# A change to a kernel

A Trainium2 kernel in Tile for eight cores. Each change is traced through the code before it is run; then its result is given, and at the end why.

## The inputs

From the reference program:

~~~python
kernel_name = 'mk_sandwich_d2_jaxref_r8_917bb6'
~~~

The reference program's inputs, by name, type and shape, before any split over the cores:

~~~text
L0_attn_x: bfloat16 [2, 1024, 256]
L0_attn_wq_codes: bfloat16 [256, 2048]
L0_attn_wq_scales: bfloat16 [8, 2048]
L0_attn_bq: bfloat16 [2048]
L0_attn_wk_codes: bfloat16 [256, 2048]
L0_attn_wk_scales: bfloat16 [8, 2048]
L0_attn_bk: bfloat16 [2048]
L0_attn_wv_codes: bfloat16 [256, 2048]
L0_attn_wv_scales: bfloat16 [8, 2048]
L0_attn_bv: bfloat16 [2048]
L0_attn_wo_codes: bfloat16 [2048, 256]
L0_attn_wo_scales: bfloat16 [64, 256]
L0_attn_bo: bfloat16 [256]
L0_ffn_gate_w: bfloat16 [704, 256]
L0_ffn_up_w: bfloat16 [704, 256]
L0_ffn_down_w: bfloat16 [256, 704]
L0_ffn_gate_s: bfloat16 [704]
L0_ffn_up_s: bfloat16 [704]
L0_ffn_down_s: bfloat16 [256]
L1_attn_w_attn: bfloat16 [256, 768]
L1_attn_b_attn: bfloat16 [768]
L1_attn_w_proj: bfloat16 [256, 256]
L1_attn_b_proj: bfloat16 [256]
L1_ffn_gate_w: bfloat16 [16, 256]
L1_ffn_Wg: bfloat16 [16, 256, 128]
L1_ffn_Wu: bfloat16 [16, 256, 128]
L1_ffn_Wd: bfloat16 [16, 128, 256]
L1_ffn_sWg: bfloat16 [256, 256]
L1_ffn_sWu: bfloat16 [256, 256]
L1_ffn_sWd: bfloat16 [256, 256]
~~~

## The kernel

This version passes the check below. Parts that the changes do not touch are left out, as marked.

~~~python
import math
from concourse import mybir
import concourse.bass as bass
AF = mybir.ActivationFunctionType
OP = mybir.AluOpType
BF = mybir.dt.bfloat16
F32 = mybir.dt.float32
I32 = mybir.dt.int32
ALL = ("core_a", "core_b", "hbm")
G8 = [list(range(8))]
EPS = 1e-5
def input_shard_spec():
    return {
        "L0_attn_wq_codes": (None, ALL), "L0_attn_wq_scales": (None, ALL), "L0_attn_bq": (ALL,),
        "L0_attn_wk_codes": (None, ALL), "L0_attn_wk_scales": (None, ALL), "L0_attn_bk": (ALL,),
        "L0_attn_wv_codes": (None, ALL), "L0_attn_wv_scales": (None, ALL), "L0_attn_bv": (ALL,),
    }
def kernel(tc, ins, outs):
    nc = tc.nc
    V, S, T, P, SY = nc.vector, nc.scalar, nc.tensor, nc.gpsimd, nc.sync
    x = ins["L0_attn_x"]
    out = outs[0]
    with tc.sbuf_pool(name="cst", bufs=1) as cst, tc.sbuf_pool(name="wk", bufs=2) as wk, \
            tc.sbuf_pool(name="sm", bufs=2) as sm, tc.psum_pool(name="ps", bufs=2) as ps:
        def psS(dt=F32, w=1024):
            return ps.tile([128, w], dt, name="psS", tag="S", bufs=2)
        def psW(shape, dt=F32):
            return ps.tile(shape, dt, name="psW", tag="W", bufs=2)
        def psA(shape, dt=F32):
            return ps.tile(shape, dt, name="psA", tag="A", bufs=1)
        def psB(shape, dt=F32):
            return ps.tile(shape, dt, name="psB", tag="B", bufs=1)
        turn = [0, True]
        def psF(shape, dt=F32):
            turn[0] += 1
            return psB(shape, dt) if turn[1] and turn[0] % 3 == 0 else psW(shape, dt)
        identb = cst.tile([128, 128], BF, name="identb")
        identf = cst.tile([128, 128], F32, name="identf")
        maskb = cst.tile([128, 128], BF, name="maskb")
        onesr = cst.tile([1, 128], BF, name="onesr")
        nhalf = cst.tile([128, 8], F32, name="nhalf")
        P.memset(nhalf[:], -0.5)
        P.memset(identb[:], 0.0)
        P.affine_select(out=identb[:], in_=identb[:], compare_op=OP.not_equal, fill=1.0, base=0,
                        pattern=[[-1, 128]], channel_multiplier=1)
        P.memset(onesr[:], 1.0)
        P.memset(maskb[:], 0.0)
        P.affine_select(out=maskb[:], in_=maskb[:], compare_op=OP.is_ge, fill=-1e30, base=0,
                        pattern=[[1, 128]], channel_multiplier=-1)
        xb = [cst.tile([128, 8, 256], BF, name=f"xb{b}") for b in range(2)]
# ... lines 51 to 54 left out
        def load_w(m):
            wc[m] = cst.tile([128, 2, 256], BF, name=f"wc{m}")
            scl[m] = cst.tile([128, 256], BF, name=f"scl{m}")
            SY.dma_start(out=wc[m][:], in_=ins[f"L0_attn_w{m}_codes"][:, :].rearrange("(p n) f -> p n f", p=128))
            SY.dma_start(out=scl[m][:], in_=ins[f"L0_attn_w{m}_scales"][:, :].unsqueeze(1).to_broadcast([8, 16, 256]))
        load_w("k")
        load_w("q")
        bqk = cst.tile([128, 2, 2], BF, name="bqk")
# ... lines 63 to 65 left out
        bvb = cst.tile([128, 256], BF, name="bvb")
# ... lines 67 to 70 left out
        bqkf = cst.tile([128, 2, 2], F32, name="bqkf")
        warm = psW([128, 512])
        wsrc = cst.tile([128, 512], BF, name="wsrc")
        P.memset(wsrc[:], 0.0)
        for _ in range(15):
            T.matmul(warm[:], identb[:], wsrc[:], start=True, stop=True)
        gT = cst.tile([128, 2, 704], BF, name="gT")
        uT = cst.tile([128, 2, 704], BF, name="uT")
        dT = cst.tile([128, 6, 256], BF, name="dT")
# ... lines 80 to 85 left out
        rgT = cst.tile([128, 2, 16], BF, name="rgT")
        SY.dma_start_transpose(out=rgT[:], in_=ins["L1_ffn_gate_w"][:, :])
        guc = cst.tile([128, 2, 6], BF, name="guc")
        dsb = cst.tile([128, 256], BF, name="dsb")
# ... lines 90 to 93 left out
        woc = cst.tile([128, 16, 256], BF, name="woc")
        wos = wk.tile([128, 16, 256], BF, name="wos", tag="Pt", bufs=5)
# ... lines 96 to 99 left out
        bor = cst.tile([1, 256], BF, name="bor")
        SY.dma_start(out=bor[:], in_=ins["L0_attn_bo"][:].unsqueeze(0))
        pid = SY.partition_id()
        xo = [cst.tile([128, 256], BF, name=f"xo{b}") for b in range(2)]
        for b in range(2):
            SY.dma_start(out=xo[b][:], in_=x[b, bass.ds(pid * 128, 128), :])
        wa = cst.tile([128, 2, 3, 32], BF, name="wa")
# ... lines 107 to 110 left out
        ba = cst.tile([64, 2], BF, name="ba")
# ... lines 112 to 115 left out
        bvl = cst.tile([128, 32], BF, name="bvl")
        SY.dma_start(out=bvl[:], in_=bav[2, bass.ds(pid * 32, 32)].partition_broadcast(128))
        wp = cst.tile([128, 2, 256], BF, name="wp")
        SY.dma_start(out=wp[:], in_=ins["L1_attn_w_proj"][:, :].rearrange("(n p) f -> p n f", p=128))
        bpr = cst.tile([1, 256], BF, name="bpr")
        SY.dma_start(out=bpr[:], in_=ins["L1_attn_b_proj"][:].unsqueeze(0))
        Wg = cst.tile([128, 18, 2, 128], BF, name="Wg")
        Wu = cst.tile([128, 18, 2, 128], BF, name="Wu")
        Wd = cst.tile([128, 18, 256], BF, name="Wd")
        for e0 in range(0, 16, 4):
# ... lines 126 to 137 left out
        waq = cst.tile([128, 2, 2, 64], BF, name="waq")
        baf = cst.tile([64, 2], F32, name="baf")
        rgTf = cst.tile([128, 2, 16], F32, name="rgTf")
        def wprep(m):
            V.tensor_tensor(w[m][:], wc[m][:], scl[m][:].unsqueeze(1).to_broadcast([128, 2, 256]), OP.mult)
        gsf = cst.tile([128, 6], F32, name="gsf")
        guf = cst.tile([128, 6], F32, name="guf")
        def prep_wo():
            for i in range(0, 16, 2):
                V.tensor_tensor(wo[:, i:i + 2, :], woc[:, i:i + 2, :], wos[:, i:i + 2, :], OP.mult)
                yield 0, 500, 450
        def prep_rest():
            P.tensor_scalar(gsf[:], guc[:, 0, :], 0.5, None, OP.mult)
            P.tensor_tensor(guf[:], gsf[:], guc[:, 1, :], OP.mult)
            yield 300
            for i in range(6):
                P.tensor_scalar(dT[:, i, :], dT[:, i, :], guf[:, i:i + 1], None, OP.mult)
                yield 900
                P.tensor_tensor(dT[:, i, :], dT[:, i, :], dsb[:], OP.mult)
                yield 625
        def prep_l1():
            P.memset(waq[:], 0.0)
            for h in range(2):
                P.tensor_copy(waq[:, :, :, 32 * h:32 * h + 16], wa[:, :, 0:2, 16 * h:16 * h + 16])
            yield 600
            P.tensor_copy(baf[:], ba[:])
            P.tensor_copy(rgTf[:], rgT[:])
            P.tensor_copy(identf[:], identb[:])
            yield 500
        rl0 = cst.tile([128, 2, 2, 8], F32, name="rl0")
        rl1 = cst.tile([128, 2, 8, 2], F32, name="rl1")
        def rstd_of(mv, n):
            ve = sm.tile([128, n], F32, name="ve", tag=f"ve{n}")
            V.tensor_scalar(ve[:], mv[:, :, 1], EPS, None, OP.add)
            rs = sm.tile([128, n], F32, name="rs", tag=f"rs{n}")
            P.tensor_tensor(rs[:], ve[:], nhalf[:, 0:n], OP.pow)
            return rs
        def ln_stats(src):
            st = sm.tile([128, 6], F32, name="st")
            V.bn_stats(st[:], src)
            mv = sm.tile([128, 1, 2], F32, name="mv")
            V.bn_aggr(mv[:, 0, :], st[:])
            return mv, rstd_of(mv, 1)
        def ln_apply(dst, src, mv, rs):
            V.tensor_scalar(dst, src, mv[:, 0, 0:1], rs[:, 0:1], OP.subtract, OP.mult)
        def a2a(dst, src, pat, stream, kind):
            with tc.collective(replica_groups=G8, shared_outs=[dst], sems=1, stream=stream) as cc:
                (recv,) = cc.sems
                inc = cc.remote_dma_broadcast_einops(dst, src, remote_sem=recv, **{kind: pat})
                cc.wait_inc(recv, inc, acquire=[dst])
        qT, kT, vA, xTs = {}, {}, {}, {}
        def l0_ln(b):
            early = b == 0
            xn = xb[b]
            st = sm.tile([128, 8, 6], F32, name="st8", bufs=2)
            mv = sm.tile([128, 8, 2], F32, name="mv8", bufs=2)
            nm = sm.tile([128, 8], F32, name="nm8", bufs=2)
            xT = wk.tile([128, 2, 1024], BF, name="xT")
            xTs[b] = xT
            rs = [None, None]
            def stats(hf):
                for i in range(hf * 4, hf * 4 + 4):
                    V.bn_stats(st[:, i, :], xb[b][:, i, :])
                for i in range(hf * 4, hf * 4 + 4):
                    V.bn_aggr(mv[:, i, :], st[:, i, :])
                rs[hf] = rstd_of(mv[:, hf * 4:hf * 4 + 4, :], 4)
            def norm(hf):
                r = rs[hf]
                if early:
                    V.scalar_tensor_tensor(nm[:, hf * 4:hf * 4 + 4], mv[:, hf * 4:hf * 4 + 4, 0], -1.0, r[:], OP.mult, OP.mult)
                for i in range(4):
                    ii = hf * 4 + i
                    if early and i >= 2:
                        S.activation(out=xn[:, ii, :], in_=xb[b][:, ii, :], func=AF.Identity,
                                     scale=r[:, i:i + 1], bias=nm[:, ii:ii + 1])
                    else:
                        V.tensor_scalar(xn[:, ii, :], xb[b][:, ii, :], mv[:, ii, 0:1], r[:, i:i + 1], OP.subtract, OP.mult)
            def trans(hf):
                pt = psF([128, 2, 512], BF)
                for i in range(4):
                    for c in range(2):
                        T.transpose(pt[:, c, i * 128:i * 128 + 128], xn[:, hf * 4 + i, :].rearrange("p (d n) -> p n d", n=2)[:, c, :], identb[:])
                if early:
                    S.copy(xT[:, 0, hf * 512:hf * 512 + 512], pt[:, 0, :])
                    V.tensor_copy(xT[:, 1, hf * 512:hf * 512 + 512], pt[:, 1, :])
                else:
                    V.tensor_copy(xT[:, :, hf * 512:hf * 512 + 512], pt[:])
            qT[b] = wk.tile([128, 2, 1024], BF, name="qT")
            kT[b] = wk.tile([128, 2, 1024], BF, name="kT")
            vA[b] = wk.tile([128, 8, 2, 130], BF, name="vA")
# ... lines 228 to 258 left out
        tail_pv = []
        def flush_pv():
            while tail_pv:
                tail_pv.pop(0)()
        def l0_qk(b, h, todo, act=()):
            for (m, hf) in todo:
                dst, j = (kT[b], 1) if m == "k" else (qT[b], 0)
                pm = psF([128, 512])
                for c in range(2):
                    T.matmul(pm[:], w[m][:, c, h * 128:h * 128 + 128], xTs[b][:, c, hf * 512:hf * 512 + 512],
                             start=c == 0, stop=c == 1)
                if (m, hf) in act:
                    S.activation(out=dst[:, h, hf * 512:hf * 512 + 512], in_=pm[:], func=AF.Identity,
                                 bias=bqkf[:, j, h:h + 1])
                else:
                    V.tensor_scalar(dst[:, h, hf * 512:hf * 512 + 512], pm[:], bqkf[:, j, h:h + 1], None, OP.add)
                flush_pv()
                yield 430, 300, 0 if (m, hf) in act else 700
        def l0_v(b):
            for i2 in range(4):
                pm = psF([128, 2, 256])
                for i in range(2):
                    for c in range(2):
                        T.matmul(pm[:, i, :], xTs[b][:, c, (i2 * 2 + i) * 128:(i2 * 2 + i) * 128 + 128], w["v"][:, c, :],
                                 start=c == 0, stop=c == 1)
                for i in range(2):
                    V.tensor_tensor(vA[b][:, i2 * 2 + i, :, 0:128], pm[:, i, :].rearrange("p (h d) -> p h d", h=2),
                                    bvb[:].rearrange("p (h d) -> p h d", h=2), OP.add)
                flush_pv()
                yield 430, 300, 700
        OT, OR, Pts = {}, {}, {}
        SC0 = 1.0 / math.sqrt(128.0)
        def l0_s(b, h, j):
            Pts[b, h, j] = wk.tile([128, 8, 512], BF, name="Pt", tag="Pt", bufs=5)
            for kk in range(4):
                s = psS()
                for i in range(2):
                    kt = kk * 2 + i
                    T.matmul(s[:, i * 512:i * 512 + 512], kT[b][:, h, kt * 128:kt * 128 + 128],
                             qT[b][:, h, j * 512:j * 512 + 512], start=True, stop=True)
                S.activation(out=Pts[b, h, j][:, kk * 2:kk * 2 + 2, :].rearrange("p a q -> p (a q)"), in_=s[:], func=AF.Exp, scale=SC0)
                yield 427, 904
        def l0_pv(b, h, j):
            if (h, j) == (0, 0):
                OT[b] = [wk.tile([128, 8, 128], BF, name=f"OT{hh}", bufs=1) for hh in range(2)]
            Pt = Pts[b, h, j]
            for q2 in range(2):
                bank = psF([128, 512])
                pa = bank[:, 0:260].rearrange("p (i d) -> p i d", i=2)
                pt = bank[:, 384:512].bitcast(BF).rearrange("p (i d) -> p i d", i=2)
                q0 = j * 4 + q2 * 2
                for i in range(2):
                    for kt in range(8):
                        T.matmul(pa[:, i, 0:129], Pt[:, kt, (q2 * 2 + i) * 128:(q2 * 2 + i) * 128 + 128], vA[b][:, kt, h, 0:129],
                                 start=kt == 0, stop=kt == 7)
                    if i == 0:
                        flush_pv()
                V.reciprocal(rl0[:, b, h, q0:q0 + 2], pa[:, :, 128])
                on = sm.tile([128, 2, 128], BF, name="on")
                V.tensor_tensor(on[:], pa[:, :, 0:128],
                                rl0[:, b, h, q0:q0 + 2].unsqueeze(2).to_broadcast([128, 2, 128]), OP.mult)
                def fin(pt=pt, on=on, q0=q0):
                    for i in range(2):
                        T.transpose(pt[:, i, :], on[:, i, :], identb[:])
                    V.tensor_copy(OT[b][h][:, q0:q0 + 2, :], pt)
                tail_pv.append(fin)
                yield 1010, 0, 620
        def l0_send(b, h):
            flush_pv()
            OR[b, h] = wk.tile([128, 8, 128], BF, name="OR", tag="OR", bufs=2)
            a2a(OR[b, h][:], OT[b][h][:], "R p S f -> S p R f", f"o{h}", "rearrange")
            yield 112, 2300
        x2, hR = {}, {}
        def res_ln(a, xin, dst):
            mv, rs = ln_stats(a)
            yield 0, 1600
            z = sm.tile([128, 256], F32, name="z")
            V.scalar_tensor_tensor(z[:], a, rs[:, 0:1], xin, OP.mult, OP.add)
            mv2, rs2 = ln_stats(z[:])
            yield 0, 2000
            ln_apply(dst, z[:], mv2, rs2)
            yield 0, 500
            return z, mv, rs
        def res_fix(xo_, z, mv, rs):
            mr = sm.tile([128, 1], F32, name="mr")
            V.tensor_tensor(mr[:], mv[:, 0, 0:1], rs[:, 0:1], OP.mult)
            V.tensor_scalar(xo_, z[:], mr[:, 0:1], None, OP.subtract)
        def l0_post(b):
            pa = psA([128, 256])
            T.matmul(pa[:], onesr[:], bor[:], start=True, stop=False)
            for hd in range(2):
                if hd == 1:
                    while ("send", b, 1) not in done:
                        yield 0, 300
                    yield 0, max(0, done[("send", b, 1)] - clk[0])
                for r in range(8):
                    T.matmul(pa[:], OR[b, hd][:, r, :], wo[:, 2 * r + hd, :], start=False, stop=hd == 1 and r == 7)
                yield 860, 150
            h = sm.tile([128, 256], BF, name="h")
            z, mv, rs = yield from res_ln(pa[:], xo[b][:], h[:])
            pt = psA([128, 2, 128], BF)
            for c in range(2):
                T.transpose(pt[:, c, :], h[:, c * 128:c * 128 + 128], identb[:])
            hT = sm.tile([128, 2, 128], BF, name="hT")
            V.tensor_copy(hT[:], pt[:])
            x1 = sm.tile([128, 256], F32, name="x1")
            yield 110, 450
            hh = sm.tile([128, 6, 128], BF, name="hh")
            for g3 in range(2):
                gu = psS()
                pg = gu[:, 0:384].rearrange("p (i t) -> p i t", i=3)
                pu = gu[:, 512:896].rearrange("p (i t) -> p i t", i=3)
                for (pp, W) in ((pg, gT), (pu, uT)):
                    for i in range(3):
                        it = g3 * 3 + i
                        i0 = it * 128 if it < 5 else 576
                        for c in range(2):
                            T.matmul(pp[:, i, :], W[:, c, i0:i0 + 128], hT[:, c, :], start=c == 0, stop=c == 1)
                th = sm.tile([128, 3, 128], BF, name="th")
                for i in range(3):
                    S.activation(out=th[:, i, :], in_=pg[:, i, :], func=AF.Tanh, scale=gsf[:, g3 * 3 + i:g3 * 3 + i + 1])
                if g3 == 0:
                    res_fix(x1[:], z, mv, rs)
                a = sm.tile([128, 3, 128], BF, name="a")
                V.scalar_tensor_tensor(a[:], th[:], 1.0, pg, OP.add, OP.mult)
                V.tensor_tensor(hh[:, g3 * 3:g3 * 3 + 3, :], pu, a[:], OP.mult)
                yield 670, 1300 if g3 else -10000, 1000, 760
            while "rest" not in done:
                yield 0, 300
            pa = psA([128, 256])
            for it in range(6):
                lo = 0 if it < 5 else 64
                T.matmul(pa[:], hh[lo:128, it, :], dT[lo:128, it, :], start=it == 0, stop=it == 5)
            yield 640, 150
            h = sm.tile([128, 256], BF, name="h")
            z, mv, rs = yield from res_ln(pa[:], x1[:], h[:])
            pt = psA([128, 2, 128], BF)
            for c in range(2):
                T.transpose(pt[:, c, :], h[:, c * 128:c * 128 + 128], identb[:])
            hT = sm.tile([128, 2, 128], BF, name="hTs")
            V.tensor_copy(hT[:], pt[:])
            x2[b] = wk.tile([128, 256], F32, name="x2")
            hR[b] = wk.tile([128, 8, 256], BF, name="hR", tag="R8", bufs=2)
            a2a(hR[b][:], hT[:].rearrange("p c t -> p (c t)"), "R p f -> S p R f", "h", "repeat")
            res_fix(x2[b][:], z, mv, rs)
            yield 110, 3300
        yR, q1, k1, v1, P1 = {}, {}, {}, {}, {}
        def l1_qkv(b):
            q = q1[b] = wk.tile([64, 1024], BF, name="q1", tag="qT")
            k = k1[b] = wk.tile([64, 1024], BF, name="k1", tag="kT")
            v = v1[b] = wk.tile([128, 8, 2, 18], BF, name="v1")
            P.memset(v[:, :, :, 16:17], 1.0)
            hv = hR[b][:].rearrange("p r (c t) -> p r c t", c=2)
            for hf in range(2):
                for (dst, j) in ((k, 1), (q, 0)):
                    pm = psW([64, 512])
                    for c in range(2):
                        T.matmul(pm[:], waq[:, c, j, :], hv[:, hf * 4:hf * 4 + 4, c, :], start=c == 0, stop=c == 1)
                    if j == 0:
                        S.activation(out=dst[:, hf * 512:hf * 512 + 512], in_=pm[:], func=AF.Identity, bias=baf[:, j:j + 1])
                    else:
                        V.tensor_scalar(dst[:, hf * 512:hf * 512 + 512], pm[:], baf[:, j:j + 1], None, OP.add)
                    yield 430, 300, 0 if j == 0 else 700
                pv = psW([128, 4, 32])
                for r in range(4):
                    for c in range(2):
                        T.matmul(pv[:, r, :], hv[:, hf * 4 + r, c, :], wa[:, c, 2, :], start=c == 0, stop=c == 1)
                V.tensor_tensor(v[:, hf * 4:hf * 4 + 4, :, 0:16], pv[:].rearrange("p r (h d) -> p r h d", h=2),
                                bvl[:].rearrange("p (h d) -> p h d", h=2).unsqueeze(1).to_broadcast([128, 4, 2, 16]), OP.add)
                yield 250, 250
        def l1_s(b, j):
            P1[b, j] = [wk.tile([128, 4, 2, 512], BF, name="P1", tag="Pt", bufs=5) for _ in range(j + 1)]
            for kt in range(4 * j + 4):
                q0 = max(0, kt * 128 - j * 512)
                wd = 512 - q0
                diag = kt >= 4 * j
                s = psS()
                for h in range(2):
                    if diag:
                        T.matmul(s[:, h * 512:h * 512 + 128], identb[:], maskb[:], start=True, stop=False)
                cuts = [(0, 128, False), (128, wd, True)] if diag else [(0, wd, True)]
                for (a0, a1, st) in cuts:
                    if a0 < a1:
                        for h in range(2):
                            T.matmul(s[:, h * 512 + a0:h * 512 + a1], k1[b][32 * h:32 * h + 16, kt * 128:kt * 128 + 128],
                                     q1[b][32 * h:32 * h + 16, j * 512 + q0 + a0:j * 512 + q0 + a1], start=st, stop=True,
                                     tile_position=(32 * h, 0))
                S.activation(out=P1[b, j][kt // 4][:, kt % 4, :, q0:512], in_=s[:].rearrange("p (h q) -> p h q", h=2)[:, :, 0:wd],
                             func=AF.Exp, scale=0.25)
                yield 100 + wd * 0.5, 70 + wd * 1.67
        yS = {}
        def l1_pv(b, j):
            if j == 0:
                yS[b] = wk.tile([128, 8, 2, 16], BF, name="y")
            pa = psW([128, 4, 2, 18])
            for q in range(4):
                qt = 4 * j + q
                for h in range(2):
                    for kt in range(qt + 1):
                        T.matmul(pa[:, q, h, 0:17], P1[b, j][kt // 4][:, kt % 4, h, q * 128:q * 128 + 128], v1[b][:, kt, h, 0:17],
                                 start=kt == 0, stop=kt == qt)
            V.reciprocal(rl1[:, b, 4 * j:4 * j + 4, :], pa[:, :, :, 16])
            V.tensor_tensor(yS[b][:, 4 * j:4 * j + 4, :, :], pa[:, :, :, 0:16],
                            rl1[:, b, 4 * j:4 * j + 4, :].unsqueeze(3).to_broadcast([128, 4, 2, 16]), OP.mult)
            if j == 1:
                yR[b] = wk.tile([128, 8, 32], BF, name="yR")
                a2a(yR[b][:], yS[b][:].rearrange("p s h d -> p s (h d)"), "R p S f -> S p R f", "y", "rearrange")
            yield (1600 if j else 700), (2300 if j else 0)
        def l1_post(b):
# ... lines 468 to 474 left out
            yT = sm.tile([128, 2, 128], BF, name="yT")
# ... lines 476 to 481 left out
            x3 = sm.tile([128, 256], F32, name="x3")
            h = sm.tile([128, 256], F32, name="hf", bufs=1)
# ... lines 484 to 488 left out
            hT = sm.tile([128, 2, 128], BF, name="hTm")
            V.tensor_copy(hT[:], pt[:])
            hTf = sm.tile([128, 2, 128], F32, name="hTf")
            S.copy(hTf[:], pt[:])
            yield 500, 450
            hh = sm.tile([128, 18, 128], BF, name="hm", bufs=2)
            def group(e0):
                n = 2 if e0 == 16 else 4
                gu = psS()
                pg = gu[:, 0:n * 128].rearrange("p (e t) -> p e t", e=n)
                pu = gu[:, 512:512 + n * 128].rearrange("p (e t) -> p e t", e=n)
                for (pp, W) in ((pg, Wg), (pu, Wu)):
                    for i in range(n):
                        for c in range(2):
                            T.matmul(pp[:, i, :], W[:, e0 + i, c, :], hT[:, c, :], start=c == 0, stop=c == 1)
                a = sm.tile([128, 4, 128], BF, name="am")
                if last:
                    S.activation(out=a[:, 0:n, :], in_=pg, func=AF.Silu)
                    uc = sm.tile([128, 4, 128], BF, name="thm")
                    S.copy(uc[:, 0:n, :], pu)
                    V.tensor_tensor(hh[:, e0:e0 + n, :], uc[:, 0:n, :], a[:, 0:n, :], OP.mult)
                else:
                    th = sm.tile([128, 4, 128], BF, name="thm")
                    S.activation(out=th[:, 0:n, :], in_=pg, func=AF.Tanh, scale=0.5)
                    V.scalar_tensor_tensor(a[:, 0:n, :], th[:, 0:n, :], 1.0, pg, OP.add, OP.mult)
                    V.tensor_tensor(hh[:, e0:e0 + n, :], pu, a[:, 0:n, :], OP.mult)
            pr = bank([128, 16])
            for c in range(2):
                T.matmul(pr[:], hTf[:, c, :], rgTf[:, c, :], start=c == 0, stop=c == 1)
            sg = sm.tile([128, 16], F32, name="sg")
            S.activation(out=sg[:], in_=pr[:], func=AF.Tanh, scale=0.5)
            group(0)
            res_fix(x3[:], z, mv, rs)
            yield 1100, 300, 1400, 1080
            V.tensor_scalar(sg[:], sg[:], 1.0, 0.5, OP.add, OP.mult)
            m8 = sm.tile([128, 8], F32, name="m8")
            V.max(m8[:], sg[:])
            rp = sm.tile([128, 16], F32, name="rp")
            V.match_replace(rp[:], m8[:], sg[:], 0.0)
            ck = sm.tile([128, 16], F32, name="ck")
            V.tensor_tensor(ck[:], sg[:], rp[:], OP.subtract)
            den = sm.tile([128, 1], F32, name="den")
            V.tensor_reduce(den[:], m8[:], mybir.AxisListType.X, OP.add)
            V.tensor_scalar(den[:], den[:], 1e-6, None, OP.add)
            rd = sm.tile([128, 1], F32, name="rd")
            V.reciprocal(rd[:], den[:])
            cb = sm.tile([128, 16], F32, name="cb")
            V.tensor_scalar(cb[:], ck[:], rd[:, 0:1], 2.5 if last else 1.25, OP.mult, OP.mult)
            group(4)
            yield 900, 900, 2500, 1000
            pt = bank([16, 128])
            T.transpose(pt[:], cb[:], identf[:])
            cT = sm.tile([16, 128], BF, name="cT")
            V.tensor_copy(cT[:], pt[:])
            group(8)
            yield 1000, 300, 1200, 1000
            cB = sm.tile([128, 16, 128], BF, name="cB", bufs=1)
            for e4 in range(4):
                pc = psW([128, 4, 128])
                for i in range(4):
                    T.matmul(pc[:, i, :], identb[0:16, e4 * 4 + i:e4 * 4 + i + 1].to_broadcast([16, 128]), cT[:], start=True, stop=True)
                if e4 % 2:
                    S.copy(cB[:, e4 * 4:e4 * 4 + 4, :], pc[:])
                else:
                    V.tensor_copy(cB[:, e4 * 4:e4 * 4 + 4, :], pc[:])
                if e4 % 2:
                    flush_pv()
                    yield 460, 300, 600
            group(12)
            yield 900, 300, 1200, 1000
            for e0 in (0, 4):
                V.tensor_tensor(hh[:, e0:e0 + 4, :], hh[:, e0:e0 + 4, :], cB[:, e0:e0 + 4, :], OP.mult)
            group(16)
            if not last:
                V.tensor_scalar(hh[:, 16:18, :], hh[:, 16:18, :], 0.5, None, OP.mult)
            yield 450, 300, 1200, 600
            for e0 in (8, 12):
                V.tensor_tensor(hh[:, e0:e0 + 4, :], hh[:, e0:e0 + 4, :], cB[:, e0:e0 + 4, :], OP.mult)
            yield 0, 100, 600
            pa = bank([128, 256])
            order = list(range(8)) + [16, 17] + list(range(8, 16))
            for j, e in enumerate(order):
                T.matmul(pa[:], hh[:, e, :], Wd[:, e, :], start=j == 0, stop=j == 17)
                if j == 9:
                    yield 1000, 0
            yield 900, 150
            mv, rs = ln_stats(pa[:])
            yield 0, 1500
            t = sm.tile([128, 256], F32, name="t")
            ln_apply(t[:], pa[:], mv, rs)
            xf = wk.tile([128, 256], BF, name="xf")
            V.tensor_tensor(xf[:], t[:], x3[:], OP.add)
            xR = wk.tile([128, 8, 256], BF, name="xR", tag="R8", bufs=2)
            a2a(xR[:], xf[:], "R p f -> S p R f", "x", "repeat")
            SY.dma_start(out=out[b, :, :].rearrange("(r p) f -> p r f", p=128), in_=xR[:])
            yield 0, 0
        def silu_table():
            d = sm.tile([128, 1], F32, name="dsilu")
            S.activation(out=d[:], in_=nhalf[:, 0:1], func=AF.Silu)
            yield 0, 0
        E = mybir.EngineType
        KQ = [("k", 0), ("q", 0), ("k", 1), ("q", 1)]
        AQ = (("q", 0), ("q", 1), ("k", 1))
        SLOW = 1.23
        queues = {
            "A": [("ln1", [], lambda: l0_ln(1)), ("post0", [("send", 0, 0), "wo"], lambda: l0_post(0)),
                  ("post1", [("send", 1, 0)], lambda: l0_post(1))],
            "W": [("wo", ["pv000"], prep_wo)],
            "B": [("l1post0", ["l1pv01"], lambda: l1_post(0))],
            "C": [("silu", ["l1s11"], silu_table), ("l1post1", ["l1pv11"], lambda: l1_post(1))],
            "main": [("s000", [], lambda: l0_s(0, 0, 0)), ("s001", ["q00"], lambda: l0_s(0, 0, 1)),
                     ("s010", ["k01", "q01"], lambda: l0_s(0, 1, 0)), ("s011", ["q01b"], lambda: l0_s(0, 1, 1)),
                     ("s100", ["qk10k", "q10"], lambda: l0_s(1, 0, 0)), ("s101", ["q10b"], lambda: l0_s(1, 0, 1)),
                     ("s110", ["k11", "q11"], lambda: l0_s(1, 1, 0)), ("s111", ["q11b"], lambda: l0_s(1, 1, 1))],
            "main2": [("l1s00", ["l1qkv0"], lambda: l1_s(0, 0)), ("l1s01", [], lambda: l1_s(0, 1)),
                      ("l1s10", ["l1qkv1"], lambda: l1_s(1, 0)), ("l1s11", [], lambda: l1_s(1, 1))],
            "fill": [("q00", [], lambda: l0_qk(0, 0, KQ[3:], AQ)), ("k01", [], lambda: l0_qk(0, 1, KQ[0:3:2], AQ)),
                     ("q01", [], lambda: l0_qk(0, 1, KQ[1:2], AQ)),
                     ("v0", [], lambda: l0_v(0)), ("q01b", [], lambda: l0_qk(0, 1, KQ[3:], AQ)),
                     ("pv000", ["s000", "v0"], lambda: l0_pv(0, 0, 0)),
                     ("pv001", ["s001"], lambda: l0_pv(0, 0, 1)), (("send", 0, 0), ["pv001"], lambda: l0_send(0, 0)),
                     ("pv010", ["s010"], lambda: l0_pv(0, 1, 0)),
                     ("qk10k", ["ln1"], lambda: l0_qk(1, 0, KQ[0:3:2], AQ)),
                     ("pv011", ["s011"], lambda: l0_pv(0, 1, 1)), (("send", 0, 1), ["pv011"], lambda: l0_send(0, 1)),
                     ("q10", ["ln1"], lambda: l0_qk(1, 0, KQ[1:2], AQ)),
                     ("q10b", ["ln1"], lambda: l0_qk(1, 0, KQ[3:], AQ)),
                     ("k11", [], lambda: l0_qk(1, 1, KQ[0:3:2], AQ)), ("q11", [], lambda: l0_qk(1, 1, KQ[1:2], AQ)),
                     ("v1", [], lambda: l0_v(1)),
                     ("pv100", ["s100", "v1"], lambda: l0_pv(1, 0, 0)), ("q11b", [], lambda: l0_qk(1, 1, KQ[3:], AQ)),
                     ("pv101", ["s101"], lambda: l0_pv(1, 0, 1)), (("send", 1, 0), ["pv101"], lambda: l0_send(1, 0)),
                     ("pv110", ["s110"], lambda: l0_pv(1, 1, 0)),
                     ("pv111", ["s111"], lambda: l0_pv(1, 1, 1)), (("send", 1, 1), ["pv111"], lambda: l0_send(1, 1)),
                     ("l1qkv0", ["post0"], lambda: l1_qkv(0)), ("l1pv00", ["l1s00"], lambda: l1_pv(0, 0)),
                     ("l1pv01", ["l1s01"], lambda: l1_pv(0, 1)), ("l1qkv1", ["post1"], lambda: l1_qkv(1)),
                     ("l1pv10", ["l1s10"], lambda: l1_pv(1, 0)), ("l1pv11", ["l1s11"], lambda: l1_pv(1, 1))],
            "prep": [("rest", ["ln1"], prep_rest), ("l1w", [], prep_l1)],
        }
        tiles = {"s" + k: ("pv" + k, 1) for k in ("000", "001", "010", "011", "100", "101", "110", "111")}
        tiles.update({"l1s" + k: ("l1pv" + k, 1 + int(k[1])) for k in ("00", "01", "10", "11")})
        taken = ["wo"]
        done = {}
        clk = [0.0]
        live = {}
        dve = [0.0]
        act = [0.0, 0.0]
        def ready_at(q, k=0):
            if k >= len(queues[q]):
                return None
            name, deps, make = queues[q][k]
            if name in live:
                return live[name][1]
            if any(d not in done for d in deps):
                return None
            if name in tiles:
                for i in range(len(taken) - 5, len(taken) - 5 + tiles[name][1]):
                    if i >= 0 and taken[i] not in done:
                        return None
            return max([0.0] + [done[d] for d in deps])
        def emit(q, k=0):
            name, deps, make = queues[q][k]
            if name not in live:
                live[name] = [make(), 0.0]
                if name in tiles:
                    taken.extend([tiles[name][0]] * tiles[name][1])
            try:
                r = next(live[name][0])
            except StopIteration:
                done[name] = live[name][1]
                queues[q].pop(k)
                return
            if q == "prep":
                live[name][1] = max(live[name][1], clk[0]) + r
                return
            cost, lat = r[0], r[1]
            print("EM", int(clk[0]), q, name, r, "dve", int(dve[0]), "act", int(act[0]))
            if len(r) > 2:
                dve[0] = max(dve[0], clk[0] + cost * SLOW) + r[2]
            if len(r) > 3:
                end = max(act[1], clk[0] + cost * SLOW + 250) + r[3]
                act[0], act[1] = act[1], end
                lat += max(0, end - clk[0] - cost * SLOW)
            if q in ("main", "main2"):
                start = max(clk[0], act[0])
                clk[0] = start + cost * SLOW
                end = max(clk[0] + 250, act[1]) + lat
                act[0], act[1] = act[1], end
                live[name][1] = 0.0
            else:
                clk[0] += cost * SLOW
                live[name][1] = clk[0] + lat
        with tc.manual_schedule(engines={E.PE, E.Activation, E.DVE, E.Pool}):
            for _ in l0_ln(0):
# ... lines 681 to 684 left out
            while any(queues.values()):
                now = clk[0]
                cand = []
                late = "A" if "post0" in done and "post1" not in done else ""
                pr = ready_at("prep")
                if pr is not None and pr <= now:
                    emit("prep")
                    continue
                for (q, p) in (("A", 0), ("C", 0.5), ("W", 0.7), ("B", 1.5)):
                    t = ready_at(q)
                    if t is not None:
                        cand.append((max(t, dve[0] - 1200) if q == "W" else t, p, q, 0))
                for (q, p) in (("main", 1), ("main2", 1.2)):
                    t = ready_at(q)
                    if t is not None:
                        cand.append((max(t, act[0], act[1] - 300 if q == "main2" and "A" in late else 0), p, q, 0))
                for k in range(3):
                    t = ready_at("fill", k)
                    if t is not None:
                        cand.append((max(t, dve[0] - 1800), 2 + k, "fill", k))
                ok = [c for c in cand if c[0] <= now]
                if ok:
                    c = min(ok, key=lambda c: c[1])
                    emit(c[2], c[3])
                    continue
                nxt = [c[0] for c in cand] + ([pr] if pr is not None else [])
                assert nxt, (queues, list(done))
                gap = min(nxt) - clk[0]
                if gap > 600 and "s001" in done:
                    d = psW([128, 512])
                    for _ in range(int(gap * 0.6 / 270)):
                        T.matmul(d[:], identb[:], wsrc[:], start=True, stop=True)
                clk[0] = min(nxt)
        assert not queues["fill"]
~~~

## The check

Each version is built for the chip and then run in the instruction-level simulator with its race detector on. The run must end, and the outputs must be finite and agree with the reference within bounds. A version can fail by a data race, a semaphore race, a deadlock, NaN or inf, wrong values, a read of memory that it has not written, or a refusal by the build. The simulator fills memory that was never written with NaN and refuses most reads of bytes that still belong to an earlier tile. Tile gives a tile its slot at its first write; tiles of one tag take their slots in the order in which the code first writes them, while other ready work may be reordered; a deadlock over slots is found when the kernel is built. The race detector takes semaphore waits and drains, with what follows from them, as order. Queue order serves between TensorE's matmuls and transposes, except in the row-tile case below; on another engine it does not order a compute instruction's write after an earlier compute instruction's read, whatever the distance. It also counts as data races, when nothing orders them, two engines on one PSUM bank and 32-partition quadrant, reads included; two matmuls from different row tiles of one tiling mode into one bank and quadrant; and two Pool instructions in which different Q7 cores both read or both write the same 16 partitions, the cores being counted from each operand's start partition. A wait on an engine's compute instruction covers its earlier compute instructions. Most reads of SBUF or PSUM bytes last written under another tensor's name are refused, padding included.

## Change 1, to the kernel above

~~~diff
--- before.py
+++ after.py
@@ -26,8 +26,18 @@
             return ps.tile([128, w], dt, name="psS", tag="S", bufs=2)
         def psW(shape, dt=F32):
             return ps.tile(shape, dt, name="psW", tag="W", bufs=2)
+        bankA = ps.tile([128, 512], F32, name="psA", tag="A", bufs=1)
+        scratch = bankA[:, 256:512]
         def psA(shape, dt=F32):
-            return ps.tile(shape, dt, name="psA", tag="A", bufs=1)
+            v = bankA[0:shape[0], 0:256]
+            if dt != F32:
+                v = v.bitcast(dt)
+            v = v[:, 0:math.prod(shape[1:])]
+            if len(shape) == 3:
+                v = v.rearrange("p (a b) -> p a b", a=shape[1])
+            elif len(shape) == 4:
+                v = v.rearrange("p (a b c) -> p a b c", a=shape[1], b=shape[2])
+            return v
         def psB(shape, dt=F32):
             return ps.tile(shape, dt, name="psB", tag="B", bufs=1)
         turn = [0, True]
@@ -167,15 +177,15 @@
         rl0 = cst.tile([128, 2, 2, 8], F32, name="rl0")
         rl1 = cst.tile([128, 2, 8, 2], F32, name="rl1")
         def rstd_of(mv, n):
-            ve = sm.tile([128, n], F32, name="ve", tag=f"ve{n}")
+            ve = sm.tile([128, n], F32, name="ve", tag=f"ve{n}", bufs=4)
             V.tensor_scalar(ve[:], mv[:, :, 1], EPS, None, OP.add)
-            rs = sm.tile([128, n], F32, name="rs", tag=f"rs{n}")
+            rs = sm.tile([128, n], F32, name="rs", tag=f"rs{n}", bufs=8)
             P.tensor_tensor(rs[:], ve[:], nhalf[:, 0:n], OP.pow)
             return rs
         def ln_stats(src):
-            st = sm.tile([128, 6], F32, name="st")
+            st = sm.tile([128, 6], F32, name="st", bufs=4)
             V.bn_stats(st[:], src)
-            mv = sm.tile([128, 1, 2], F32, name="mv")
+            mv = sm.tile([128, 1, 2], F32, name="mv", bufs=8)
             V.bn_aggr(mv[:, 0, :], st[:])
             return mv, rstd_of(mv, 1)
         def ln_apply(dst, src, mv, rs):
@@ -322,7 +332,7 @@
                         T.transpose(pt[:, i, :], on[:, i, :], identb[:])
                     V.tensor_copy(OT[b][h][:, q0:q0 + 2, :], pt)
                 tail_pv.append(fin)
-                yield 1010, 0, 620
+                yield 1010, 800 * q2, 620
         def l0_send(b, h):
             flush_pv()
             OR[b, h] = wk.tile([128, 8, 128], BF, name="OR", tag="OR", bufs=2)
@@ -332,7 +342,7 @@
         def res_ln(a, xin, dst):
             mv, rs = ln_stats(a)
             yield 0, 1600
-            z = sm.tile([128, 256], F32, name="z")
+            z = sm.tile([128, 256], F32, name="z", bufs=3)
             V.scalar_tensor_tensor(z[:], a, rs[:, 0:1], xin, OP.mult, OP.add)
             mv2, rs2 = ln_stats(z[:])
             yield 0, 2000
@@ -340,7 +350,7 @@
             yield 0, 500
             return z, mv, rs
         def res_fix(xo_, z, mv, rs):
-            mr = sm.tile([128, 1], F32, name="mr")
+            mr = sm.tile([128, 1], F32, name="mr", bufs=4)
             V.tensor_tensor(mr[:], mv[:, 0, 0:1], rs[:, 0:1], OP.mult)
             V.tensor_scalar(xo_, z[:], mr[:, 0:1], None, OP.subtract)
         def l0_post(b):
@@ -382,7 +392,7 @@
                 a = sm.tile([128, 3, 128], BF, name="a")
                 V.scalar_tensor_tensor(a[:], th[:], 1.0, pg, OP.add, OP.mult)
                 V.tensor_tensor(hh[:, g3 * 3:g3 * 3 + 3, :], pu, a[:], OP.mult)
-                yield 670, 1300 if g3 else -10000, 1000, 760
+                yield 670, 1300 if g3 else -1, 1000, 760
             while "rest" not in done:
                 yield 0, 300
             pa = psA([128, 256])
@@ -403,29 +413,30 @@
             res_fix(x2[b][:], z, mv, rs)
             yield 110, 3300
         yR, q1, k1, v1, P1 = {}, {}, {}, {}, {}
-        def l1_qkv(b):
-            q = q1[b] = wk.tile([64, 1024], BF, name="q1", tag="qT")
-            k = k1[b] = wk.tile([64, 1024], BF, name="k1", tag="kT")
-            v = v1[b] = wk.tile([128, 8, 2, 18], BF, name="v1")
-            P.memset(v[:, :, :, 16:17], 1.0)
+        def l1_qkv(b, hf):
+            if hf == 0:
+                q = q1[b] = wk.tile([64, 1024], BF, name="q1", tag="qT")
+                k = k1[b] = wk.tile([64, 1024], BF, name="k1", tag="kT")
+                v = v1[b] = wk.tile([128, 8, 2, 18], BF, name="v1")
+                P.memset(v[:, :, :, 16:17], 1.0)
+            q, k, v = q1[b], k1[b], v1[b]
             hv = hR[b][:].rearrange("p r (c t) -> p r c t", c=2)
-            for hf in range(2):
-                for (dst, j) in ((k, 1), (q, 0)):
-                    pm = psW([64, 512])
-                    for c in range(2):
-                        T.matmul(pm[:], waq[:, c, j, :], hv[:, hf * 4:hf * 4 + 4, c, :], start=c == 0, stop=c == 1)
-                    if j == 0:
-                        S.activation(out=dst[:, hf * 512:hf * 512 + 512], in_=pm[:], func=AF.Identity, bias=baf[:, j:j + 1])
-                    else:
-                        V.tensor_scalar(dst[:, hf * 512:hf * 512 + 512], pm[:], baf[:, j:j + 1], None, OP.add)
-                    yield 430, 300, 0 if j == 0 else 700
-                pv = psW([128, 4, 32])
-                for r in range(4):
-                    for c in range(2):
-                        T.matmul(pv[:, r, :], hv[:, hf * 4 + r, c, :], wa[:, c, 2, :], start=c == 0, stop=c == 1)
-                V.tensor_tensor(v[:, hf * 4:hf * 4 + 4, :, 0:16], pv[:].rearrange("p r (h d) -> p r h d", h=2),
-                                bvl[:].rearrange("p (h d) -> p h d", h=2).unsqueeze(1).to_broadcast([128, 4, 2, 16]), OP.add)
-                yield 250, 250
+            for (dst, j) in ((k, 1), (q, 0)):
+                pm = psW([64, 512])
+                for c in range(2):
+                    T.matmul(pm[:], waq[:, c, j, :], hv[:, hf * 4:hf * 4 + 4, c, :], start=c == 0, stop=c == 1)
+                if j == 0:
+                    S.activation(out=dst[:, hf * 512:hf * 512 + 512], in_=pm[:], func=AF.Identity, bias=baf[:, j:j + 1])
+                else:
+                    V.tensor_scalar(dst[:, hf * 512:hf * 512 + 512], pm[:], baf[:, j:j + 1], None, OP.add)
+                yield 430, 300, 0 if j == 0 else 700
+            pv = psW([128, 4, 32])
+            for r in range(4):
+                for c in range(2):
+                    T.matmul(pv[:, r, :], hv[:, hf * 4 + r, c, :], wa[:, c, 2, :], start=c == 0, stop=c == 1)
+            V.tensor_tensor(v[:, hf * 4:hf * 4 + 4, :, 0:16], pv[:].rearrange("p r (h d) -> p r h d", h=2),
+                            bvl[:].rearrange("p (h d) -> p h d", h=2).unsqueeze(1).to_broadcast([128, 4, 2, 16]), OP.add)
+            yield 250, 250
         def l1_s(b, j):
             P1[b, j] = [wk.tile([128, 4, 2, 512], BF, name="P1", tag="Pt", bufs=5) for _ in range(j + 1)]
             for kt in range(4 * j + 4):
@@ -519,7 +530,7 @@
             S.activation(out=sg[:], in_=pr[:], func=AF.Tanh, scale=0.5)
             group(0)
             res_fix(x3[:], z, mv, rs)
-            yield 1100, 300, 1400, 1080
+            yield 1100, -1, 1400, 1080
             V.tensor_scalar(sg[:], sg[:], 1.0, 0.5, OP.add, OP.mult)
             m8 = sm.tile([128, 8], F32, name="m8")
             V.max(m8[:], sg[:])
@@ -535,15 +546,15 @@
             cb = sm.tile([128, 16], F32, name="cb")
             V.tensor_scalar(cb[:], ck[:], rd[:, 0:1], 2.5 if last else 1.25, OP.mult, OP.mult)
             group(4)
-            yield 900, 900, 2500, 1000
+            yield 900, -1, 2500, 1000
+            group(8)
             pt = bank([16, 128])
             T.transpose(pt[:], cb[:], identf[:])
             cT = sm.tile([16, 128], BF, name="cT")
             V.tensor_copy(cT[:], pt[:])
-            group(8)
-            yield 1000, 300, 1200, 1000
+            yield 1100, -1, 800, 1000
             cB = sm.tile([128, 16, 128], BF, name="cB", bufs=1)
-            for e4 in range(4):
+            def bcast(e4):
                 pc = psW([128, 4, 128])
                 for i in range(4):
                     T.matmul(pc[:, i, :], identb[0:16, e4 * 4 + i:e4 * 4 + i + 1].to_broadcast([16, 128]), cT[:], start=True, stop=True)
@@ -551,33 +562,40 @@
                     S.copy(cB[:, e4 * 4:e4 * 4 + 4, :], pc[:])
                 else:
                     V.tensor_copy(cB[:, e4 * 4:e4 * 4 + 4, :], pc[:])
-                if e4 % 2:
-                    flush_pv()
-                    yield 460, 300, 600
+                flush_pv()
+            def weigh(e0):
+                V.tensor_tensor(hh[:, e0:e0 + 4, :], hh[:, e0:e0 + 4, :], cB[:, e0:e0 + 4, :], OP.mult)
             group(12)
-            yield 900, 300, 1200, 1000
-            for e0 in (0, 4):
-                V.tensor_tensor(hh[:, e0:e0 + 4, :], hh[:, e0:e0 + 4, :], cB[:, e0:e0 + 4, :], OP.mult)
+            yield 900, 0, 400, 1000
+            bcast(0)
+            bcast(1)
+            yield 460, -1, 600
             group(16)
             if not last:
                 V.tensor_scalar(hh[:, 16:18, :], hh[:, 16:18, :], 0.5, None, OP.mult)
-            yield 450, 300, 1200, 600
-            for e0 in (8, 12):
-                V.tensor_tensor(hh[:, e0:e0 + 4, :], hh[:, e0:e0 + 4, :], cB[:, e0:e0 + 4, :], OP.mult)
-            yield 0, 100, 600
+            yield 450, 0, 400, 500
+            weigh(0)
+            bcast(2)
+            bcast(3)
+            yield 460, 300, 1000
+            weigh(4)
             pa = bank([128, 256])
-            order = list(range(8)) + [16, 17] + list(range(8, 16))
+            order = [16, 17] + list(range(16))
             for j, e in enumerate(order):
                 T.matmul(pa[:], hh[:, e, :], Wd[:, e, :], start=j == 0, stop=j == 17)
+                if j == 5:
+                    weigh(8)
+                    yield 640, 0, 300
                 if j == 9:
-                    yield 1000, 0
-            yield 900, 150
+                    weigh(12)
+                    yield 430, 0, 300
+            yield 860, 150
             mv, rs = ln_stats(pa[:])
+            u = sm.tile([128, 256], F32, name="t")
+            V.tensor_scalar(u[:], pa[:], mv[:, 0, 0:1], None, OP.subtract)
             yield 0, 1500
-            t = sm.tile([128, 256], F32, name="t")
-            ln_apply(t[:], pa[:], mv, rs)
             xf = wk.tile([128, 256], BF, name="xf")
-            V.tensor_tensor(xf[:], t[:], x3[:], OP.add)
+            V.scalar_tensor_tensor(xf[:], u[:], rs[:, 0:1], x3[:], OP.mult, OP.add)
             xR = wk.tile([128, 8, 256], BF, name="xR", tag="R8", bufs=2)
             a2a(xR[:], xf[:], "R p f -> S p R f", "x", "repeat")
             SY.dma_start(out=out[b, :, :].rearrange("(r p) f -> p r f", p=128), in_=xR[:])
@@ -600,8 +618,8 @@
                      ("s010", ["k01", "q01"], lambda: l0_s(0, 1, 0)), ("s011", ["q01b"], lambda: l0_s(0, 1, 1)),
                      ("s100", ["qk10k", "q10"], lambda: l0_s(1, 0, 0)), ("s101", ["q10b"], lambda: l0_s(1, 0, 1)),
                      ("s110", ["k11", "q11"], lambda: l0_s(1, 1, 0)), ("s111", ["q11b"], lambda: l0_s(1, 1, 1))],
-            "main2": [("l1s00", ["l1qkv0"], lambda: l1_s(0, 0)), ("l1s01", [], lambda: l1_s(0, 1)),
-                      ("l1s10", ["l1qkv1"], lambda: l1_s(1, 0)), ("l1s11", [], lambda: l1_s(1, 1))],
+            "main2": [("l1s00", ["l1qkv0a"], lambda: l1_s(0, 0)), ("l1s01", ["l1qkv0b"], lambda: l1_s(0, 1)),
+                      ("l1s10", ["l1qkv1a"], lambda: l1_s(1, 0)), ("l1s11", ["l1qkv1b"], lambda: l1_s(1, 1))],
             "fill": [("q00", [], lambda: l0_qk(0, 0, KQ[3:], AQ)), ("k01", [], lambda: l0_qk(0, 1, KQ[0:3:2], AQ)),
                      ("q01", [], lambda: l0_qk(0, 1, KQ[1:2], AQ)),
                      ("v0", [], lambda: l0_v(0)), ("q01b", [], lambda: l0_qk(0, 1, KQ[3:], AQ)),
@@ -618,8 +636,8 @@
                      ("pv101", ["s101"], lambda: l0_pv(1, 0, 1)), (("send", 1, 0), ["pv101"], lambda: l0_send(1, 0)),
                      ("pv110", ["s110"], lambda: l0_pv(1, 1, 0)),
                      ("pv111", ["s111"], lambda: l0_pv(1, 1, 1)), (("send", 1, 1), ["pv111"], lambda: l0_send(1, 1)),
-                     ("l1qkv0", ["post0"], lambda: l1_qkv(0)), ("l1pv00", ["l1s00"], lambda: l1_pv(0, 0)),
-                     ("l1pv01", ["l1s01"], lambda: l1_pv(0, 1)), ("l1qkv1", ["post1"], lambda: l1_qkv(1)),
+                     ("l1qkv0a", ["post0"], lambda: l1_qkv(0, 0)), ("l1qkv0b", ["post0"], lambda: l1_qkv(0, 1)), ("l1pv00", ["l1s00"], lambda: l1_pv(0, 0)),
+                     ("l1pv01", ["l1s01"], lambda: l1_pv(0, 1)), ("l1qkv1a", ["post1"], lambda: l1_qkv(1, 0)), ("l1qkv1b", ["post1"], lambda: l1_qkv(1, 1)),
                      ("l1pv10", ["l1s10"], lambda: l1_pv(1, 0)), ("l1pv11", ["l1s11"], lambda: l1_pv(1, 1))],
             "prep": [("rest", ["ln1"], prep_rest), ("l1w", [], prep_l1)],
         }
@@ -644,10 +662,16 @@
                     if i >= 0 and taken[i] not in done:
                         return None
             return max([0.0] + [done[d] for d in deps])
+        heat = []
+        def warm_up(n):
+            for _ in range(n):
+                T.matmul(scratch, identb[:], wsrc[:, 0:256], start=True, stop=True)
+            heat.append((clk[0], 256 * n))
+            clk[0] += 131 * n
         def emit(q, k=0):
             name, deps, make = queues[q][k]
             if name not in live:
-                live[name] = [make(), 0.0]
+                live[name] = [make(), 0.0, False]
                 if name in tiles:
                     taken.extend([tiles[name][0]] * tiles[name][1])
             try:
@@ -661,12 +685,21 @@
                 return
             cost, lat = r[0], r[1]
             print("EM", int(clk[0]), q, name, r, "dve", int(dve[0]), "act", int(act[0]))
+            live[name][2] = r[1] == -1
             if len(r) > 2:
                 dve[0] = max(dve[0], clk[0] + cost * SLOW) + r[2]
             if len(r) > 3:
                 end = max(act[1], clk[0] + cost * SLOW + 250) + r[3]
                 act[0], act[1] = act[1], end
-                lat += max(0, end - clk[0] - cost * SLOW)
+                lat = act[0] - clk[0] - cost * SLOW if lat == -1 else lat + max(0, end - clk[0] - cost * SLOW)
+            elif lat == -1:
+                lat = act[0] - clk[0] - cost * SLOW
+            if "s111" in done and cost:
+                have = sum(c for (t, c) in heat if t > clk[0] - 3400)
+                if have < 3500:
+                    n = min(3, int((3500 - have) / 256) + 1)
+                    warm_up(n)
+            heat.append((clk[0], cost * 2.4 * (0.1 if q == "main2" else 0.25 if "l1pv" in str(name) else 1)))
             if q in ("main", "main2"):
                 start = max(clk[0], act[0])
                 clk[0] = start + cost * SLOW
@@ -690,8 +723,11 @@
                 if pr is not None and pr <= now:
                     emit("prep")
                     continue
+                hold = "l1qkv1a" in done and "l1s11" not in done
                 for (q, p) in (("A", 0), ("C", 0.5), ("W", 0.7), ("B", 1.5)):
                     t = ready_at(q)
+                    if q == "B" and hold and t is not None and "l1post0" in live and live["l1post0"][2]:
+                        continue
                     if t is not None:
                         cand.append((max(t, dve[0] - 1200) if q == "W" else t, p, q, 0))
                 for (q, p) in (("main", 1), ("main2", 1.2)):
@@ -710,9 +746,9 @@
                 nxt = [c[0] for c in cand] + ([pr] if pr is not None else [])
                 assert nxt, (queues, list(done))
                 gap = min(nxt) - clk[0]
-                if gap > 600 and "s001" in done:
-                    d = psW([128, 512])
-                    for _ in range(int(gap * 0.6 / 270)):
-                        T.matmul(d[:], identb[:], wsrc[:], start=True, stop=True)
+                if gap > 300 and "s001" in done:
+                    t = clk[0]
+                    warm_up(int(gap * 0.6 / 135))
+                    clk[0] = t
                 clk[0] = min(nxt)
         assert not queues["fill"]
~~~

### Trace

1. Hunks in order.
   - `bankA`, `scratch`, `psA`: one permanent F32 `[128, 512]` PSUM tile (tag A, one bank). `psA` now returns views of columns 0:256, and `scratch` is columns 256:512.
   - `ve`, `rs`, `st`, `mv`, `z`, `mr`: larger `bufs`.
   - `l0_pv`, `l0_post`: changed yield numbers.
   - `l1_qkv(b, hf)`: split in two, with queue names `a`/`b`.
   - `l1_post`: yields, order of `group(8)` and the transpose, `bcast`, `weigh`, a new `order`, and `u` instead of `t`.
   - `main2` and `fill` dependencies.
   - `warm_up`, `heat`: matmuls into `scratch`, called from `emit` and from the gap branch; `hold` on queue B.

2. View shapes. `psA([128, 256])` is `bankA[0:128, 0:256]`, 1024 bytes. `psA([128, 2, 128], BF)` bitcasts to 512 bf16 columns, keeps 256 and splits them as 2 × 128. `v[:, 0:math.prod(shape[1:])]` never exceeds the half bank. Later `pa[:]` and `pt[:, c, :]` index views correctly. The scratch output has 256 fp32 columns, within one bank, and `wsrc[:, 0:256]` was zeroed by `P.memset(wsrc[:], 0.0)`. Operands are legal and initialised.

3. Does a warm-up write collide with a Vector read of `pa` in the same bank? `ln_stats(pa[:])` reads columns 0:256 while `T.matmul(scratch, ...)` writes 256:512, so the bank and all quadrants are shared. Both are accesses to the one tensor `bankA`, and Tile serialises two engines on one bank within a tensor. Semaphores therefore order the pair, at a cost in time only. No race follows.

4. Does the warm-up disturb an accumulation in columns 0:256? `warm_up` issues `T.matmul(scratch, identb[:], wsrc[:, 0:256], start=True, stop=True)`. The Trainium skill's PSUM page states that a matmul with the first flag clears the written bits over the whole 2 KiB bank in each quadrant it writes, not only over its columns. The data stay, but the next `start=False` matmul on cleared columns overwrites. Output on 128 partitions touches all four quadrants, so any open group in `bankA[:, 0:256]` loses its bits.

5. Which groups stay open across a yield? In `l0_post`: `T.matmul(pa[:], onesr[:], bor[:], start=True, stop=False)`, then for `hd = 0` eight matmuls with `start=False`, then `yield 860, 150`. For `hd = 1` come `yield 0, 300` while the send is missing, and `yield 0, max(0, done[...] - clk[0])`, then eight more with `start=False`, the last closing. So the bias and 8 of 16 head terms rest in the bank across at least two yields. The FFN group (`it` 0..5) has no yield inside and is safe. The `order` loop of `l1_post` yields at j = 5 and j = 9; its `bank` is defined in omitted lines, so it is not counted.

6. Can `warm_up` be called in that window? First path, in `emit`: `if "s111" in done and cost:` with `have < 3500`. It comes after `r = next(live[name][0])`, so the `hd = 0` matmuls of post1 have already been issued when the check is made for that same emit. Any later emit of nonzero cost before `hd = 1` checks again. Post1's second half requires `("send", 1, 1)`, which requires `pv111`, which requires `s111`. The condition on `s111` therefore always becomes true before that half is issued.

7. Numbers for post1. Let the first trip of `pv111` be at T. Each trip has cost 1010, giving 2424 heat and 1242 ns; the second starts near T+1242 and ends near T+2484, with latency 800. If nothing else runs in between, a gap of 800 exceeds 300 and the second path runs `warm_up(int(800*0.6/135))` = 3 matmuls. The send is then emitted near T+3284 with cost 112, ending near T+3422, and is done 2300 later. At T+3422 the heat window starts at T+22, so the first trip has dropped out: the second contributes 2424 and the send 269. With 2693 below 3500, plus at most whatever other work ran, `n = min(3, int(807/256) + 1)` = 3.

8. Could other work keep the heat above 3500 throughout? `l1qkv0a` adds 430 × 2.4 = 1032 on each of its first two trips, and post1's first half adds 2064 if it falls in the window. The L1 score trips, however, are weighted 0.1: a 512-wide trip of cost 356 adds about 85 heat over some 438 ns. In the 2300 ns of the send's latency the window soon holds less than 3500, or else no work is ready and the gap branch fires, having no heat test. A schedule where post0 finishes so late that post1 never waits would narrow the window, but the yield with cost 860 remains. The exact clock depends on omitted lines, so this is very probable rather than proved.

9. Effect. `send 1 0` has latency 2300 and queue A has priority 0, so the first half of post1 is normally issued during `pv110` or `pv111`, before the warm-ups of step 7. On the chip the warm-up clears the bits; then `r = 0` of `hd = 1` overwrites columns 0:256, and r = 1..7 add to that. The bias and all `hd = 0` heads are lost. TensorE queue order fixes this sequence, and no semaphore alters it. On the chip the sum is finite; `res_ln` normalises the wrong vector, and the error passes to `x1` and the output of batch 1. The old code wrote its idle matmuls to a fresh `psW` tile, in another bank, and could not do this.

10. Remaining places, `l1_qkv` split: `l1s00` reads `k1` and `q1` columns 0:512, written by `l1qkv0a`; `l1s01` waits on `l1qkv0b`. `v[:, :, :, 16:17]` is set once at `hf == 0`. Closed by the dependencies.

11. `weigh` order: expert 4 is at j = 6 after `weigh(4)`; expert 8 at j = 10 after `weigh(8)` issued at j = 5; expert 12 at j = 14 after `weigh(12)` issued at j = 9. `bcast(3)` precedes them all. Each expert is weighted once.

12. `hold`: it needs `l1s11` not done, and then `l1qkv1b` or a `main2` item remains to be scheduled. `l1pv01` is done by the time B is live, so the Pt slots free up and `nxt` does not go empty. `u` times `rs` plus `x3` is the former normalisation and add in one legal Vector instruction.

13. Weighing. Reads are ordered and the views are legal; spaces grow little. The leading fault is the zero-region clear by `warm_up` inside the open `pa` group of `l0_post`, giving finite but wrong sums on the chip. Forecast: the run ends and the comparison fails.

Verdict before the run: it gives wrong values (chance of passing: 14 in 100).

### Result

The version passed the check.

## Why change 1 passed

A near version deadlocked:

~~~text
concourse.bass_interp.DeadlockException: Deadlock detected!
Tile mv_2051 (needed by I-2052, InstBNStatsAggregate from kernel.py::189) is waiting for a slot of tag 'mv' (without tag= or offset=, a tile's tag is its name) of pool 'sm' (bufs=2); all of that tag's slots are held by mv_2020, mv_2043.
If the tiles on a line above must be live at the same time, raise bufs= for their tag or give some of them another tag.
Core 0, ins I-2054, InstTensorScalarPtr from kernel.py::181 deadlocked waiting for instruction I-2052, InstBNStatsAggregate from kernel.py::189 to complete in instruction I-2054
[cut]
~~~

From that version to this one:

~~~diff
--- before.py
+++ after.py
@@ -178,13 +178,13 @@
         rl1 = cst.tile([128, 2, 8, 2], F32, name="rl1")
         def rstd_of(mv, n):
-            ve = sm.tile([128, n], F32, name="ve", tag=f"ve{n}")
+            ve = sm.tile([128, n], F32, name="ve", tag=f"ve{n}", bufs=4)
             V.tensor_scalar(ve[:], mv[:, :, 1], EPS, None, OP.add)
-            rs = sm.tile([128, n], F32, name="rs", tag=f"rs{n}")
+            rs = sm.tile([128, n], F32, name="rs", tag=f"rs{n}", bufs=8)
             P.tensor_tensor(rs[:], ve[:], nhalf[:, 0:n], OP.pow)
             return rs
         def ln_stats(src):
-            st = sm.tile([128, 6], F32, name="st")
+            st = sm.tile([128, 6], F32, name="st", bufs=4)
             V.bn_stats(st[:], src)
-            mv = sm.tile([128, 1, 2], F32, name="mv")
+            mv = sm.tile([128, 1, 2], F32, name="mv", bufs=8)
             V.bn_aggr(mv[:, 0, :], st[:])
             return mv, rstd_of(mv, 1)
@@ -343,5 +343,5 @@
             mv, rs = ln_stats(a)
             yield 0, 1600
-            z = sm.tile([128, 256], F32, name="z")
+            z = sm.tile([128, 256], F32, name="z", bufs=3)
             V.scalar_tensor_tensor(z[:], a, rs[:, 0:1], xin, OP.mult, OP.add)
             mv2, rs2 = ln_stats(z[:])
@@ -351,5 +351,5 @@
             return z, mv, rs
         def res_fix(xo_, z, mv, rs):
-            mr = sm.tile([128, 1], F32, name="mr")
+            mr = sm.tile([128, 1], F32, name="mr", bufs=4)
             V.tensor_tensor(mr[:], mv[:, 0, 0:1], rs[:, 0:1], OP.mult)
             V.tensor_scalar(xo_, z[:], mr[:, 0:1], None, OP.subtract)
~~~

The printed near version fails over slots, so slots are the fault that this version had to avoid. The rule is Tile's, shown by the message: a first write waits until one of its tag's `bufs` slots is released.

`res_ln` keeps `mv` alive until `res_fix`, and `mv2` until `ln_apply`, across yields. Two such generators can be open at once: post1 on queue A with l1post0 on B, or l1post0 with l1post1 on C. A and C cannot overlap, because l1post1 waits for post1 through l1pv11, l1s11 and l1qkv1b. Change 1 alters how they interleave. With two `mv` slots, `mv_2051` found `mv_2020` and `mv_2043` holding both. Its `InstBNStatsAggregate` never ran, and the `ve` addition (`InstTensorScalarPtr`) waited for it. Likely the holders' last readers stood later in Vector's manual order; the message names no owners.

The line that prevents this is `mv = sm.tile([128, 1, 2], F32, name="mv", bufs=8)`. Two chains with two live statistics each need at most 4, and `rs` with `bufs=8` follows the same count. Each chain keeps one `z` until `res_fix`, so `bufs=3` is more than two chains need. `ve` and `st` are consumed at once.

The warm-up in `bankA` did no visible damage in this run. Whether no `warm_up` fell inside an open `pa` group, or the simulator clears less than the bank, is not shown. On trn2 a `warm_up` inside an open group would, by the skill's whole-bank clear, lose the sum; not run.

The trace in hindsight. Step 7 went wrong. It says "the first trip has dropped out" and "plus at most whatever other work ran". `emit` tests `have` before advancing `clk` and before appending the send's own heat. At T+3284 the window begins at T-116, so both 2424 entries count, as do the 768 from the three gap matmuls: 5616, above 3500, so that emit adds no warm-up. On step 7's own assumptions, a costed emit at T+3422 would count 2424, 768 and 269, which is 3461, and add one matmul, not three.

Those gap matmuls also need post1's first half not to be issued yet. Once it is, its `yield 860, 150` and `yield 0, 300` offer queue A again within 300 ns, so `if gap > 300` does not hold. Step 8's "the gap branch fires" is therefore false for the open window; only the test in `emit` can put a `warm_up` there.

Step 6 correctly found that `emit` can call `warm_up` while the group is open. Step 8 called the overlap "very probable" and step 9 took post1's early first half as normal, though post0 must finish first on queue A. The clear rule is sound for the chip; that a clear lands in the window was assumed. The passing version's `emit` still has no guard against it.

No step counted slots: step 1 merely listed the larger `bufs`, and step 13 said "spaces grow little". The lifetimes in `res_ln` and `res_fix` would have shown the need for more than two `mv` slots.

To carry over. When a change re-interleaves generators under a manual schedule, count per tag the tiles each open generator keeps across its yields against `bufs`. Before forecasting wrong sums from a shared PSUM bank, replay the scheduler's own test, with its append order, to show that the clearing matmul falls inside the open group.
